# A change to a kernel

A Trainium2 kernel in Tile for eight cores. Each change is traced through the code before it is run; then its result is given, and at the end why.

## The inputs

From the reference program:

~~~python
kernel_name = 'mk_conv_attn_hybrid_d2_conv_nhwc384_0b9d5f'
~~~

The reference program's inputs, by name, type and shape, before any split over the cores:

~~~text
x: bfloat16 [8, 32, 32, 384]
L0_conv_qkv_w: bfloat16 [384, 1152]
L0_conv_qkv_b: bfloat16 [1152]
L0_conv_proj_w: bfloat16 [384, 384]
L0_conv_proj_b: bfloat16 [384]
L0_conv_rel_pos_h: bfloat16 [63, 64]
L0_conv_rel_pos_w: bfloat16 [63, 64]
L1_attn_Wq: bfloat16 [384, 384]
L1_attn_Wk: bfloat16 [384, 384]
L1_attn_Wv: bfloat16 [384, 384]
L1_attn_Wo: bfloat16 [384, 384]
L1_attn_bo: bfloat16 [384]
L1_ffn_c_fc_1: bfloat16 [1536, 32]
L1_ffn_c_fc_2: bfloat16 [1, 12]
L1_ffn_c_proj_1: bfloat16 [32, 1536]
L1_ffn_c_proj_2: bfloat16 [12, 1]
~~~

## The kernel

This version passes the check below.

~~~python
import numpy as np
from contextlib import ExitStack
from concourse import bass, mybir
from concourse.kernels.custom_comms.operand import get_peer_info
from concourse.libnrt import ArmIdentity
BF = mybir.dt.bfloat16
F32 = mybir.dt.float32
ACT = mybir.ActivationFunctionType
ALU = mybir.AluOpType
ET = mybir.EngineType
T = 1024
C = 384
NS = 8
NH = 6
SCALE = 0.125
def input_shard_spec():
    return {"x": (("core_a", "core_b", "hbm"), None, None, None)}
class Sched:
    def __init__(self, kinds):
        self.ops, self.kinds = [], kinds
        self.slots = {k: [0.0] * n for k, n in kinds.items()}
        self.held = {}
        self.nrel, self.relt = {}, {}
    def preheld(self, kind, idx, key):
        self.slots[kind][idx] = None
        self.held.setdefault(key, []).append((kind, idx))
    def op(self, eng, fn, deps=(), acq=(), rel=(), t=0.0, tbl=None):
        o = dict(eng=eng, fn=fn, deps=[d for d in deps if d is not None], acq=acq, rel=rel, t=t, tbl=tbl,
                 i=len(self.ops), end=None)
        self.ops.append(o)
        for r in rel:
            self.nrel[r] = self.nrel.get(r, 0) + 1
        return o
    def run(self, window=60.0):
        free, table = {}, None
        todo = list(self.ops)
        while todo:
            cands = []
            for o in todo:
                if any(d["end"] is None for d in o["deps"]):
                    continue
                t, ok = o["t"], True
                need = [kind for kind, _ in o["acq"]]
                for kind in set(need):
                    fr = sorted(x for x in self.slots[kind] if x is not None)
                    if len(fr) < need.count(kind):
                        ok = False
                        break
                    t = max(t, fr[need.count(kind) - 1])
                if not ok:
                    continue
                best = None
                for e, d in o["eng"].items():
                    st = t
                    for p in o["deps"]:
                        st = max(st, p["end"] + (180 if p["on"] != e else (0 if e in ("PE", "ACT") else 60)))
                    st = max(st, free.get(e, 0.0))
                    if o["tbl"] and e == "ACT" and table and table != o["tbl"]:
                        st += 1283
                    if best is None or st + d < best[0] + best[2]:
                        best = (st, e, d)
                cands.append((best[0], o, best))
                if len(cands) > 150:
                    break
            assert cands, "scheduler is stuck"
            lo = min(c[0] for c in cands)
            st, o, (_, e, d) = min((c for c in cands if c[0] <= lo + window), key=lambda c: c[1]["i"])
            for kind, key in o["acq"]:
                sl = self.slots[kind]
                i = min((j for j in range(len(sl)) if sl[j] is not None), key=lambda j: sl[j])
                sl[i] = None
                self.held.setdefault(key, []).insert(0, (kind, i))
            o["on"], o["end"] = e, st + d
            free[e] = st + d
            if o["tbl"] and e == "ACT":
                table = o["tbl"]
            o["fn"](e)
            for r in o["rel"]:
                self.nrel[r] -= 1
                self.relt[r] = max(self.relt.get(r, 0.0), o["end"])
                if self.nrel[r] == 0:
                    for kind, i in self.held[r]:
                        self.slots[kind][i] = self.relt[r] + 180
            todo.remove(o)
    def slot(self, key):
        return self.held[key][0][1]
def kernel(tc, ins, outs):
    nc = tc.nc
    out = outs[0]
    with ExitStack() as es:
        pool = lambda name, bufs=1, **kw: es.enter_context(tc.tile_pool(name=name, bufs=bufs, **kw))
        cst, per = pool("cst"), pool("per")
        psp = pool("psp", 1, space=bass.MemoryType.PSUM)
        cache = {}
        qk1 = per.tile([128, 3, 2, T], BF, name="qk1")
        ao = per.tile([128, NS, C], BF, name="ao")
        x1 = per.tile([128, NS, C], F32, name="x1")
        x_sb = per.tile([128, NS, C], BF, name="x_sb")
        rbuf = per.tile([128, 2, NS, NH], F32, name="rbuf")
        vaug = per.tile([128, NS, NH, 65], BF, name="vaug")
        aug = per.tile([128, 2, NH, T], BF, name="aug")
        qaug, kaug = aug[:, 0], aug[:, 1]
        misc = per.tile([128, 12288], BF, name="misc")
        xT = misc[:, 0:3072].rearrange("p (k t) -> p k t", k=3)
        xn1T = xT
        wqkv = misc[:, 3072:6528].rearrange("p (k n) -> p k n", k=3)
        fc1 = misc[:, 6528:6912].rearrange("p (f a) -> p f a", f=12)
        pj1 = misc[0:32, 6912:8448]
        gmat = misc[:, 8448:9600].rearrange("p (k n) -> p k n", k=3)
        evs = [aug[:, i].rearrange("p h t -> p (h t)").rearrange("p (r s f) -> p r s f", r=8, s=2) for i in range(2)]
        evs += [misc[:, i * 6144:(i + 1) * 6144].rearrange("p (r s f) -> p r s f", r=8, s=2) for i in range(2)]
        pT = [per.tile([128, NS, T], BF, name=f"pT{i}") for i in range(2)]
        p1 = [pT[i // 2][:, (i % 2) * 4:(i % 2) * 4 + 4, :].rearrange("p a b -> p (a b)")
              .rearrange("p (r n) -> p r n", r=2) for i in range(4)]
        aTb = [per.tile([128, 3, 128], BF, name=f"aT{i}") for i in range(4)]
        xnb = [per.tile([128, C], BF, name=f"xn{i}") for i in range(3)]
        tyb = [per.tile([128, 32, 12], F32, name=f"ty{i}") for i in range(2)]
        tob = [per.tile([128, 32, 12], F32, name=f"to{i}") for i in range(2)]
        hTb = [per.tile([128, 12, 256], BF, name=f"hT{i}") for i in range(2)]
        obs = [per.tile([128, 2, C], BF, name=f"ob{i}") for i in range(4)]
        xv = ins["x"][:, :, :, :].rearrange("b h w c -> (b h w) c").rearrange("(s p) c -> p s c", p=128)
        ident = cst.tile([128, 128], BF, name="ident")
        idn = np.eye(128, dtype=np.float32)
        ii = np.arange(C)
        gm = (ii[:, None] // 12 == ii[None, :] // 12).astype(np.float32)
        r, tok = np.arange(64), np.arange(T)
        oh = np.where(r[:, None] < 32, tok[None, :] // 32 == 31 - r[:, None],
                      tok[None, :] % 32 == 63 - r[:, None]).astype(np.float32)
        import ml_dtypes
        idn, gm, oh = (a.astype(ml_dtypes.bfloat16) for a in (idn, gm, oh))
        cid = nc.inline_tensor(idn, name="c_ident")
        cgm = nc.inline_tensor(gm, name="c_gmat")
        coh = nc.inline_tensor(oh, name="c_onehot")
        nc.sync.dma_start(out=x_sb[:, 0:4, :], in_=xv[:, 0:4, :])
        nc.scalar.dma_start(out=ident[:], in_=cid[:, :])
        nc.scalar.dma_start(out=x_sb[:, 4:8, :], in_=xv[:, 4:8, :])
        relhw = per.tile([63, 2, 2, 64], BF, name="relhw")
        qkb = per.tile([128, 3, 3], BF, name="qkb")
        nc.sync.dma_start(out=gmat[:], in_=cgm.rearrange("(k p) n -> p k n", p=128))
        wv_ = ins["L0_conv_qkv_w"].rearrange("(k p) n -> p k n", p=128)
        nc.sync.dma_start(out=wqkv[:, :, 0:2 * C], in_=wv_[:, :, 0:2 * C])
        with nc.allow_non_contiguous_dma(reason="small bias"):
            nc.sync.dma_start(out=qkb[:].rearrange("p w t -> p (w t)"),
                              in_=ins["L0_conv_qkv_b"].rearrange("(j p) -> p j", p=128))
        for i, nme in enumerate(("L0_conv_rel_pos_h", "L0_conv_rel_pos_w")):
            nc.sync.dma_start(out=relhw[:, i, :, :], in_=ins[nme][:, :].unsqueeze(1).to_broadcast([63, 2, 64]))
        kv = kaug.rearrange("p (h two) t -> p h two t", two=2)
        for par in range(2):
            rows = slice(64, 128) if par == 0 else slice(0, 64)
            for hh in ((0, 1), (1, 3)):
                nc.sync.dma_start(out=kv[rows, hh[0]:hh[1], par, :],
                                  in_=coh[:, :].unsqueeze(1).to_broadcast([64, hh[1] - hh[0], T]))
        def bcast(name, ap, n):
            t = cst.tile([128, n], BF, name="b_" + name)
            nc.sync.dma_start(out=t[:], in_=ap.unsqueeze(0).to_broadcast([128, n]))
            return t
        def load_w(name):
            t = cst.tile([128, 3, C], BF, name="w_" + name)
            nc.sync.dma_start(out=t[:], in_=ins[name].rearrange("(k p) n -> p k n", p=128))
            return t
        vb = bcast("vb", ins["L0_conv_qkv_b"][2 * C:3 * C], C)
        nc.sync.dma_start(out=wqkv[:, :, 2 * C:], in_=wv_[:, :, 2 * C:])
        pb = bcast("pb", ins["L0_conv_proj_b"][:], C)
        wp0 = load_w("L0_conv_proj_w")
        wq1 = load_w("L1_attn_Wq")
        wk1 = load_w("L1_attn_Wk")
        wv1 = load_w("L1_attn_Wv")
        wo1 = load_w("L1_attn_Wo")
        bo1 = bcast("bo", ins["L1_attn_bo"][:], C)
        c2 = bcast("c2", ins["L1_ffn_c_fc_2"].rearrange("a b -> (a b)"), 12)
        p2 = bcast("p2", ins["L1_ffn_c_proj_2"].rearrange("a b -> (a b)"), 12)
        nc.sync.dma_start(out=fc1[:], in_=ins["L1_ffn_c_fc_1"].rearrange("(f p) a -> p f a", p=128))
        nc.sync.dma_start(out=pj1[:], in_=ins["L1_ffn_c_proj_1"][:, :])
        es.enter_context(tc.manual_schedule(engines={ET.PE, ET.Activation, ET.DVE, ET.Pool}))
        mhalf = cst.tile([128, 8], F32, name="mhalf")
        nc.gpsimd.memset(mhalf[:], -0.5)
        nc.gpsimd.memset(vaug[:, :, :, 64:65], 1.0)
        nc.gpsimd.memset(misc[:, 9600:12288], 0.0)
        nc.gpsimd.memset(misc[32:64, 6912:8448], 0.0)
        nc.gpsimd.memset(misc[64:128, 6912:8448], 0.0)
        dummy = cst.tile([128, 1], F32, name="dummy")
        shift = cst.tile([128, 1], F32, name="shift")
        nc.gpsimd.memset(shift[:], -20.0)
        ones = cst.tile([128, 1], BF, name="ones")
        nc.gpsimd.memset(ones[:], 1.0)
        flall = cst.tile([1, 8, 16], F32, name="flall")
        flg = cst.tile([1, 16], F32, name="flg")
        flgi = cst.tile([1, 1], mybir.dt.int32, name="flgi")
        nmx = cst.tile([128, 128], F32, name="nmx")
        cmask = cst.tile([128, 128], BF, name="cmask")
        nc.gpsimd.memset(cmask[:], 0.0)
        nc.gpsimd.affine_select(out=cmask[:], in_=cmask[:], compare_op=ALU.is_ge, fill=-1e30, base=0,
                                pattern=[[-1, 128]], channel_multiplier=1)
        nc.scalar.activation(out=dummy[:], in_=mhalf[:, 0:1], func=ACT.Exp)
        def build(safe):
            S = Sched({"S": 2, "g": 4, "pT": 2, "p1": 4, "aT": 4, "xn": 3, "ty": 2, "to": 2, "hT": 2})
            ccs = ExitStack()
            op = S.op
            G = lambda key: [("g", key)]
            PT = {}
            def ps(kind, key, shape, dt):
                i = S.slot(key)
                shp = [128, 1024] if kind == "S" else [128, 512]
                t = psp.tile(shape, dt, name=f"{kind}{i}", tag=f"{kind}{i}")
                PT[key] = t
                return t
            def eng(e):
                return {"DVE": nc.vector, "Pool": nc.gpsimd}[e]
            def copy(e, o, i):
                if e == "ACT":
                    nc.scalar.copy(out=o, in_=i)
                else:
                    eng(e).tensor_copy(out=o, in_=i)
            def small(name, shape, dt=F32):
                if name not in cache:
                    cache[name] = cst.tile(shape, dt, name=name)
                return cache[name]
            st = small("st", [128, 3, 2, 6])
            nrm = {}
            bns = []
            for hf in range(2):
                for k in range(3):
                    key = ("tr", k, hf)
                    def f(e, k=k, hf=hf, key=key):
                        pt = ps("g", key, [128, 512], BF)
                        for j in range(4):
                            s = hf * 4 + j
                            nc.tensor.transpose(pt[:, j * 128:(j + 1) * 128], x_sb[:, s, k * 128:(k + 1) * 128], ident[:])
                    a = op({"PE": 430}, f, acq=G(key), t=3400.0 + 1100 * hf)
                    b = op({"ACT": 478}, lambda e, k=k, hf=hf, key=key: copy(e, xT[:, k, hf * 512:(hf + 1) * 512], PT[key][:]),
                           deps=[a], rel=[key])
                    bns.append(op({"DVE": 602}, lambda e, k=k, hf=hf: nc.vector.bn_stats(
                        out=st[:, k, hf, :], in_=xT[:, k, hf * 512:(hf + 1) * 512]), deps=[b]))
            mvx = small("mvx", [128, 3, 3])
            hi, lo = small("hi", [128, 3, 3], BF), small("lo", [128, 3, 3], BF)
            def f_agg(e):
                for k in range(3):
                    nc.vector.bn_aggr(out=mvx[:, k, 0:2], in_=st[:, k, :, :].rearrange("p a b -> p (a b)"))
                nc.vector.tensor_mul(mvx[:, :, 2], mvx[:, :, 0], mvx[:, :, 0])
                nc.vector.tensor_copy(out=hi[:], in_=mvx[:])
                nc.vector.tensor_tensor(out=lo[:], in0=mvx[:], in1=hi[:], op=ALU.subtract)
            agg = op({"DVE": 900}, f_agg, deps=bns)
            def warmup(name, n, cols, deps):
                if safe:
                    return None
                def f(e):
                    pt = ps("S", name, [128, 1024], F32)
                    for j in range(n):
                        nc.tensor.matmul(pt[:, 0:cols], lhsT=xT[:, 0, 0:128], rhs=xT[:, 0, 0:cols], start=True, stop=True)
                a = op({"PE": n * cols / 1.2}, f, deps=deps, acq=[("S", name)])
                op({"ACT": 70}, lambda e: nc.scalar.copy(out=dummy[:], in_=PT[name][:, 0:1]), deps=[a], rel=[name])
                return a
            w0 = warmup("warm0", 5, 512, bns[4:5])
            def f_gst(e):
                gst = ps("g", "gst", [128, 3, 3], F32)
                for m in range(3):
                    ks = [k for k in range(3) if abs(k - m) < 2]
                    mms = [(k, q) for q in (hi, lo) for k in ks]
                    for n, (k, q) in enumerate(mms):
                        nc.tensor.matmul(gst[:, m, :], lhsT=gmat[:, k, m * 128:(m + 1) * 128], rhs=q[:, k, :],
                                         start=(n == 0), stop=(n == len(mms) - 1))
            gst_ = op({"PE": 350}, f_gst, deps=[agg], acq=G("gst"))
            gs = small("gs", [128, 3])
            gv = small("gv", [128, 3])
            gu = small("gu", [128, 3])
            def f_gs(e):
                g = PT["gst"]
                nc.vector.tensor_scalar(out=gs[:], in0=g[:, :, 0], scalar1=1.0 / 12, scalar2=None, op0=ALU.mult)
                nc.vector.reduce_sum(out=gv[:], in_=g[:, :, 1:3], axis=mybir.AxisListType.X)
                nc.vector.tensor_mul(gu[:], gs[:], gs[:])
                nc.vector.scalar_tensor_tensor(out=gv[:], in0=gv[:], scalar=1.0 / 12, in1=gu[:], op0=ALU.mult,
                                               op1=ALU.subtract)
                nc.vector.tensor_scalar(out=gv[:], in0=gv[:], scalar1=0.0, scalar2=1e-5, op0=ALU.max, op1=ALU.add)
            a = op({"DVE": 700}, f_gs, deps=[gst_], rel=["gst"])
            a = op({"Pool": 824}, lambda e: nc.gpsimd.tensor_tensor(out=gv[:], in0=gv[:], in1=mhalf[:, 0:3], op=ALU.pow),
                   deps=[a])
            warmup("warm1", 4, 512, [gst_])
            for hf in range(2):
                for k in range(3):
                    def f(e, k=k, hf=hf):
                        v = xT[:, k, hf * 512:(hf + 1) * 512]
                        eng(e).tensor_scalar(out=v, in0=v, scalar1=gs[:, k:k + 1], scalar2=gv[:, k:k + 1],
                                             op0=ALU.subtract, op1=ALU.mult)
                    nrm[k, hf] = op({"DVE": 320}, f, deps=[a])
            nh = lambda hf: [nrm[k, hf] for k in range(3)]
            relT = small("relT", [128, 2, 63], BF)
            bqk = small("bqk", [128, 2, 3])
            rt = []
            for i in () if safe else range(2):
                def f(e, i=i):
                    pt = ps("g", ("rt", i), [128, 64], BF)
                    nc.tensor.transpose(pt[:, 0:63], relhw[:, i, :, :].rearrange("p a c -> p (a c)"), ident[0:63, 0:63])
                a = op({"PE": 60}, f, acq=G(("rt", i)), t=6500.0)
                rt.append(op({"ACT": 110}, lambda e, i=i: copy(e, relT[:, i, :], PT["rt", i][:, 0:63]),
                             deps=[a], rel=[("rt", i)]))
            def f_bq(e):
                nc.gpsimd.tensor_copy(out=bqk[:], in_=qkb[:, 0:2, :])
                nc.gpsimd.tensor_scalar(out=bqk[:, 1, :], in0=bqk[:, 1, :], scalar1=SCALE, scalar2=None, op0=ALU.mult)
            bq = None if safe else op({"Pool": 300}, f_bq, t=7000.0)
            QE = {}
            def qk0(hp, w, hf):
                fs = slice(hf * 512, (hf + 1) * 512)
                key = ("qk", hp, w, hf)
                def f(e):
                    p = ps("g", key, [128, 512], F32)
                    for k in range(3):
                        nc.tensor.matmul(p[:], lhsT=wqkv[:, k, w * C + hp * 128:w * C + (hp + 1) * 128],
                                         rhs=xT[:, k, fs], start=(k == 0), stop=(k == 2))
                a = op({"PE": 800}, f, deps=nh(hf), acq=G(key))
                dst = qaug if w == 0 else kaug
                sc = 1.0 if w == 0 else SCALE
                def g(e):
                    for par in range(2):
                        rr = slice(64 * par, 64 * par + 64)
                        o, i, b = dst[rr, 2 * hp + par, fs], PT[key][rr], bqk[rr, w, hp:hp + 1]
                        if e == "ACT":
                            nc.scalar.activation(out=o, in_=i, func=ACT.Identity, bias=b, scale=sc)
                        else:
                            nc.vector.tensor_scalar(out=o, in0=i, scalar1=sc, scalar2=b, op0=ALU.mult, op1=ALU.add)
                opts = {"DVE": 1316, "ACT": 1142} if hp == 0 else {"DVE": 1316}
                QE[hp, w, hf] = op(opts, g, deps=[a, bq], rel=[key])
            RE = {}
            def rel0(hp, hf, mid=None):
                keys = [("rel", hp, hf, par) for par in range(2)]
                prev, b0 = [], hf * 512
                for half in range(2):
                    def f(e, half=half):
                        if half == 0:
                            for k in keys:
                                ps("g", k, [128, 512], F32)
                        for i in range(16):
                            for par in range(2):
                                rows = slice(64 * par, 64 * par + 64)
                                q = qaug[rows, 2 * hp + par, :]
                                p0 = 64 * (1 - par)
                                t = PT[keys[par]]
                                if i % 2 == 0:
                                    h = 8 * half + i // 2
                                    cs = slice(h * 32, h * 32 + 32)
                                    nc.tensor.matmul(t[p0:p0 + 32, cs], lhsT=relT[rows, 0, hf * 16 + h:hf * 16 + h + 32],
                                                     rhs=q[:, b0 + h * 32:b0 + h * 32 + 32])
                                w = 16 * half + i
                                nc.tensor.matmul(t[p0 + 32:p0 + 64, bass.ds(w, 16, step=32)],
                                                 lhsT=relT[rows, 1, w:w + 32], rhs=q[:, bass.ds(b0 + w, 16, step=32)])
                    deps = [QE[hp, 0, hf]] + rt
                    acq = [("g", k) for k in keys] if half == 0 else ()
                    if half and mid:
                        mid()
                    prev = [op({"PE": 640}, f, deps=deps + prev, acq=acq)]
                for par in range(2):
                    def g(e, par=par):
                        p0 = 64 * (1 - par)
                        copy(e, qaug[p0:p0 + 64, 2 * hp + par, b0:b0 + 512], PT[keys[par]][p0:p0 + 64, :])
                    opts = {"DVE": 598, "ACT": 478} if hp == 0 else {"DVE": 598}
                    RE[2 * hp + par, hf] = op(opts, g, deps=prev, rel=[keys[par]])
            VE = {}
            def v0(s):
                key = ("v0", s)
                def f(e):
                    p = ps("g", key, [128, C], F32)
                    for k in range(3):
                        nc.tensor.matmul(p[:], lhsT=xT[:, k, s * 128:(s + 1) * 128], rhs=wqkv[:, k, 2 * C:],
                                         start=(k == 0), stop=(k == 2))
                a = op({"PE": 600}, f, deps=nh(s // 4), acq=G(key))
                VE[s] = op({"DVE": 469}, lambda e: nc.vector.tensor_tensor(
                    out=vaug[:, s, :, 0:64], in0=PT[key][:].rearrange("p (h d) -> p h d", h=NH),
                    in1=vb[:].rearrange("p (h d) -> p h d", h=NH), op=ALU.add), deps=[a], rel=[key])
            EX = {}
            def s0(h, kt):
                key = ("s0", h, kt)
                def f(e):
                    p = ps("S", key, [128, T], F32)
                    for hf in range(2):
                        nc.tensor.matmul(p[:, hf * 512:(hf + 1) * 512], lhsT=kaug[:, h, kt * 128:(kt + 1) * 128],
                                         rhs=qaug[:, h, hf * 512:(hf + 1) * 512], start=True, stop=True)
                deps = [QE[h // 2, w, hf] for w in range(2) for hf in range(2)] + [RE[h, hf] for hf in range(2)]
                a = op({"PE": 540}, f, deps=deps, acq=[("S", key)])
                EX[h, kt] = op({"ACT": 920}, lambda e: nc.scalar.activation(
                    out=pT[S.slot(("pT", h))][:, kt, :], in_=PT[key][:], func=ACT.Exp,
                    bias=shift[:, 0:1]), deps=[a, EX.get((h, 0))],
                    acq=[("pT", ("pT", h))] if kt == 0 else (), rel=[key], tbl="exp")
            NM = [0]
            def pack(src, n, scale, prev, first, dst, slotkey, key):
                j = NM[0]
                NM[0] += 1
                pk_ = ("hT", key)
                nm = nmx[:, j:j + 1]
                def fmax(e):
                    nc.vector.reduce_max(out=nm, in_=PT[key][:, 0:n * 128], axis=mybir.AxisListType.X)
                    nc.vector.tensor_scalar(out=nm, in0=nm, scalar1=-scale, scalar2=None, op0=ALU.mult)
                a = op({"DVE": 1300}, fmax, deps=prev)
                def fexp(e):
                    p = hTb[S.slot(pk_)][:].rearrange("p a b -> p (a b)")
                    nc.scalar.activation(out=p[:, 0:n * 128], in_=PT[key][:, 0:n * 128], func=ACT.Exp, bias=nm,
                                         scale=scale)
                a = op({"ACT": 920}, fexp, deps=[a], acq=[("hT", pk_)], rel=[key], tbl="exp")
                kg = [("pk", key, q) for q in range((n + 3) // 4)]
                def ftr(e):
                    p = hTb[S.slot(pk_)][:].rearrange("p a b -> p (a b)")
                    for q, k_ in enumerate(kg):
                        pt = ps("g", k_, [128, 512], BF)
                        for i in range(4 * q, min(n, 4 * q + 4)):
                            nc.tensor.transpose(pt[:, (i % 4) * 128:(i % 4 + 1) * 128], p[:, i * 128:(i + 1) * 128],
                                                ident[:])
                a = op({"PE": 600}, ftr, deps=[a], acq=[("g", k_) for k_ in kg], rel=[pk_])
                def fcp(e):
                    for i in range(n):
                        nc.vector.tensor_copy(out=dst(i), in_=PT[kg[i // 4]][:, (i % 4) * 128:(i % 4 + 1) * 128])
                return op({"DVE": 150 * n}, fcp, deps=[a, first], acq=[slotkey] if first is None else (), rel=kg)
            def s0_safe(h, s):
                key = ("ss", h, s)
                def f(e):
                    p = ps("S", key, [128, T], F32)
                    for hf in range(2):
                        nc.tensor.matmul(p[:, hf * 512:(hf + 1) * 512], lhsT=qaug[:, h, s * 128:(s + 1) * 128],
                                         rhs=kaug[:, h, hf * 512:(hf + 1) * 512], start=True, stop=True)
                deps = [QE[h // 2, w, hf] for w in range(2) for hf in range(2)] + [RE[h, hf] for hf in range(2)]
                a = op({"PE": 540}, f, deps=deps, acq=[("S", key)])
                EX[h, s] = pack(None, NS, 1.0, [a], EX.get((h, 0)),
                                lambda kt: pT[S.slot(("pT", h))][:, kt, s * 128:(s + 1) * 128],
                                ("pT", ("pT", h)), key)
            PN = {}
            def pv0(h, s):
                g, j = divmod(s, 4)
                key = ("po", h, g)
                def f(e):
                    if j == 0:
                        ps("g", key, [128, 4, 65], F32)
                    pt = pT[S.slot(("pT", h))]
                    for kt in range(NS):
                        nc.tensor.matmul(PT[key][:, j, :], lhsT=pt[:, kt, s * 128:(s + 1) * 128], rhs=vaug[:, kt, h, :],
                                         start=(kt == 0), stop=(kt == NS - 1))
                deps = [EX[h, kt] for kt in range(NS)] + [VE[i] for i in range(NS)] + ([PN[h, s - 1]] if j else [])
                rel = [("pT", h)]
                PN[h, s] = op({"PE": 270}, f, deps=deps, acq=G(key) if j == 0 else (), rel=rel)
                if j == 3:
                    def n(e):
                        po = PT[key]
                        rz = rbuf[:, 0, g * 4:(g + 1) * 4, h:h + 1]
                        nc.vector.reciprocal(rz, po[:, :, 64:65])
                        nc.vector.tensor_tensor(out=ao[:, g * 4:(g + 1) * 4, h * 64:(h + 1) * 64], in0=po[:, :, 0:64],
                                                in1=rz.to_broadcast([128, 4, 64]), op=ALU.mult)
                    PN[h, "n", g] = op({"DVE": 560}, n, deps=[PN[h, s]], rel=[key])
            fc1T = small("fc1T", [32, 12, 128], BF)
            pj1T = small("pj1T", [128, 12, 32], BF)
            PREP = []
            def prep(g):
                if safe:
                    return
                key = ("prep", g)
                if g < 3:
                    def f(e):
                        pt = ps("g", key, [32, 512], BF)
                        for j in range(4):
                            nc.tensor.transpose(pt[:, j * 128:(j + 1) * 128], fc1[:, g * 4 + j, :], ident[:])
                    o = lambda: fc1T[:, g * 4:(g + 1) * 4, :].rearrange("p a b -> p (a b)")
                else:
                    def f(e):
                        pt = ps("g", key, [128, 12 * 32], BF)
                        for i in range(12):
                            nc.tensor.transpose(pt[:, i * 32:(i + 1) * 32], pj1[:, i * 128:(i + 1) * 128], ident[0:32, 0:32])
                    o = lambda: pj1T[:].rearrange("p a b -> p (a b)")
                a = op({"PE": 300}, f, acq=G(key), t=25000.0)
                PREP.append(op({"DVE": 330}, lambda e: copy(e, o(), PT[key][:]), deps=[a], rel=[key]))
            qk0(0, 0, 0)
            qk0(0, 0, 1)
            rel0(0, 0, lambda: qk0(0, 1, 0))
            v0(0)
            rel0(0, 1, lambda: qk0(0, 1, 1))
            v0(1)
            X1 = {}
            for h in range(NH):
                hp, par = divmod(h, 2)
                for kt in range(NS):
                    (s0_safe if safe else s0)(h, kt)
                    if h == 0 and kt < 6:
                        v0(kt + 2)
                    if h > 0:
                        pv0(h - 1, kt)
                    if par == 0 and hp < 2 and kt in (1, 3, 5, 7):
                        qk0(hp + 1, *divmod((kt - 1) // 2, 2))
                    if par == 1 and hp < 2 and kt in (0, 3):
                        rel0(hp + 1, kt // 3)
                    if h == 4 and kt % 2 == 0:
                        prep(kt // 2)
                    if h == 2:
                        X1[kt] = op({"Pool": 864}, lambda e, s=kt: nc.gpsimd.tensor_tensor(
                            out=x1[:, s, :], in0=x_sb[:, s, :], in1=pb[:], op=ALU.add), t=15000.0)
            for s in range(NS):
                pv0(NH - 1, s)
            def tpose(src, deps, name, dst=None, dkeys=()):
                key = ("t", name)
                def f(e):
                    pt = ps("g", key, [128, 3, 128], BF)
                    for k in range(3):
                        nc.tensor.transpose(pt[:, k, :], src(k), ident[:])
                a = op({"PE": 230}, f, deps=deps, acq=G(key), rel=dkeys)
                return op({"ACT": 371, "DVE": 280}, lambda e: copy(e, dst(), PT[key][:]), deps=[a], rel=[key],
                          acq=[("aT", ("aT", name))] if dst is None else ())
            def tao(s, deps, name):
                key, k2 = ("t", name), ("aT", name)
                def f(e):
                    pt = ps("g", key, [128, 3, 128], BF)
                    for k in range(3):
                        nc.tensor.transpose(pt[:, k, :], ao[:, s, k * 128:(k + 1) * 128], ident[:])
                a = op({"PE": 230}, f, deps=deps, acq=G(key))
                return op({"ACT": 371, "DVE": 280}, lambda e: copy(e, aTb[S.slot(k2)][:], PT[key][:]), deps=[a],
                          acq=[("aT", k2)], rel=[key])
            def proj(s, wt, deps, name):
                key, k2 = ("pj", name), ("aT", name)
                def f(e):
                    p = ps("g", key, [128, C], F32)
                    for k in range(3):
                        nc.tensor.matmul(p[:], lhsT=aTb[S.slot(k2)][:, k, :], rhs=wt[:, k, :], start=(k == 0), stop=(k == 2))
                a = op({"PE": 600}, f, deps=deps, acq=G(key), rel=[k2])
                return op({"DVE": 469}, lambda e: nc.vector.tensor_tensor(
                    out=x1[:, s, :], in0=PT[key][:], in1=x1[:, s, :], op=ALU.add), deps=[a], rel=[key])
            def ln_stats(s, dep, name):
                mvs, stt, rs = small("mv" + name, [128, 2]), small("st" + name, [128, 6]), small("rs" + name, [128, 1])
                def f(e):
                    nc.vector.bn_stats(out=stt[:], in_=x1[:, s, :])
                    nc.vector.bn_aggr(out=mvs[:], in_=stt[:])
                a = op({"DVE": 700}, f, deps=[dep])
                def g(e):
                    nc.gpsimd.tensor_scalar(out=rs[:], in0=mvs[:, 1:2], scalar1=1e-5, scalar2=None, op0=ALU.add)
                    nc.gpsimd.tensor_tensor(out=rs[:], in0=rs[:], in1=mhalf[:, 0:1], op=ALU.pow)
                return mvs, rs, a, op({"Pool": 780}, g, deps=[a])
            TX, QK, V1, BO = {}, {}, {}, {}
            def a_unit(s):
                g = s // 4
                a = tao(s, [PN[h, "n", g] for h in range(NH)], f"a{s}")
                a = proj(s, wp0, [a, X1[s]], f"a{s}")
                mvs, rs, b, c = ln_stats(s, a, f"1_{s}")
                k2 = ("xn", s)
                def f(e):
                    nc.vector.tensor_scalar(out=xnb[S.slot(k2)][:], in0=x1[:, s, :], scalar1=mvs[:, 0:1],
                                            scalar2=rs[:, 0:1], op0=ALU.subtract, op1=ALU.mult)
                d = op({"DVE": 400}, f, deps=[c], acq=[("xn", k2)])
                BO[s] = op({"Pool": 864}, lambda e: nc.gpsimd.tensor_tensor(out=x1[:, s, :], in0=x1[:, s, :], in1=bo1[:],
                                                                          op=ALU.add), deps=[d])
                key = ("tx", s)
                def f2(e):
                    pt = ps("g", key, [128, 3, 128], BF)
                    for k in range(3):
                        nc.tensor.transpose(pt[:, k, :], xnb[S.slot(k2)][:, k * 128:(k + 1) * 128], ident[:])
                a = op({"PE": 230}, f2, deps=[d], acq=G(key), rel=[k2])
                TX[s] = op({"ACT": 371, "DVE": 280}, lambda e: copy(e, xn1T[:, :, s * 128:(s + 1) * 128], PT[key][:]),
                           deps=[a], rel=[key])
            def qkv1(c):
                ts = slice(c * 256, (c + 1) * 256)
                for hp in range(3):
                    key = ("q1", c, hp)
                    def f(e, hp=hp, key=key):
                        p = ps("g", key, [128, 2, 256], F32)
                        for w, wt in enumerate((wq1, wk1)):
                            for k in range(3):
                                nc.tensor.matmul(p[:, w, :], lhsT=wt[:, k, hp * 128:(hp + 1) * 128], rhs=xn1T[:, k, ts],
                                                 start=(k == 0), stop=(k == 2))
                    a = op({"PE": 800}, f, deps=[TX[2 * c], TX[2 * c + 1]], acq=G(key))
                    QK[c, hp] = op({"ACT": 478, "DVE": 598}, lambda e, hp=hp, key=key: copy(e, qk1[:, hp, :, ts], PT[key][:]),
                                   deps=[a], rel=[key])
                for s in (2 * c, 2 * c + 1):
                    key = ("v1", s)
                    def f(e, s=s, key=key):
                        p = ps("g", key, [128, C], F32)
                        for k in range(3):
                            nc.tensor.matmul(p[:], lhsT=xn1T[:, k, s * 128:(s + 1) * 128], rhs=wv1[:, k, :],
                                             start=(k == 0), stop=(k == 2))
                    a = op({"PE": 600}, f, deps=[TX[s]], acq=G(key))
                    V1[s] = op({"ACT": 371, "DVE": 469}, lambda e, s=s, key=key: copy(
                        e, vaug[:, s, :, 0:64], PT[key][:].rearrange("p (h d) -> p h d", h=NH)),
                        deps=[a, PN[NH - 1, 7]], rel=[key])
            N1, EXL = {}, {}
            def attn1(c, hp):
                pk = ("p1", c, hp)
                nk = 2 * c + 2
                exs = []
                if safe:
                    NM[0] = 0
                    for par in range(2):
                        for i in range(2):
                            s = 2 * c + i
                            key = ("s1s", s, hp, par)
                            def f(e, s=s, par=par, key=key):
                                p = ps("S", key, [128, T], F32)
                                pr = slice(64 * par, 64 * par + 64)
                                w = (s + 1) * 128
                                for b in range(0, w, 512):
                                    e_ = min(w, b + 512)
                                    dg = e_ == w
                                    nc.tensor.matmul(p[:, b:e_], lhsT=qk1[pr, hp, 0, s * 128:(s + 1) * 128],
                                                     rhs=qk1[pr, hp, 1, b:e_], start=True, stop=not dg)
                                    if dg:
                                        nc.tensor.matmul(p[:, w - 128:w], lhsT=ident[:], rhs=cmask[:], start=False,
                                                         stop=True)
                            a = op({"PE": 700}, f, deps=[QK[j, hp] for j in range(c + 1)], acq=[("S", key)])
                            def dst(kt, i=i, par=par):
                                off = kt * 256 + (128 if (i == 1 and kt < 2 * c + 1) else 0)
                                return p1[S.slot(pk)][:, par, off:off + 128]
                            exs.append(pack(None, s + 1, SCALE, [a], exs[0] if exs else None, dst, ("p1", pk), key))
                for j in () if safe else range(c + 1):
                    key = ("s1", c, hp, j)
                    last = j == c
                    w = 384 if last else 512
                    def f(e, j=j, key=key, last=last):
                        p = ps("S", key, [128, 2, 512], F32)
                        for i in range(2):
                            kt = 2 * j + i
                            n, q0 = (128, c * 256 + 128) if last and i == 1 else (256, c * 256)
                            for par in range(2):
                                pr = slice(64 * par, 64 * par + 64)
                                nc.tensor.matmul(p[:, par, i * 256:i * 256 + n],
                                                 lhsT=qk1[pr, hp, 1, kt * 128:(kt + 1) * 128],
                                                 rhs=qk1[pr, hp, 0, q0:q0 + n], start=True, stop=True)
                    a = op({"PE": 340}, f, deps=[QK[c, hp], QK[j, hp]], acq=[("S", key)])
                    exs.append(op({"ACT": 920 if not last else 710}, lambda e, j=j, key=key, w=w: nc.scalar.activation(
                        out=p1[S.slot(pk)][:, :, j * 512:j * 512 + w], in_=PT[key][:, :, 0:w], func=ACT.Exp, scale=SCALE),
                        deps=[a] + exs[:1], acq=[("p1", pk)] if j == 0 else (), rel=[key], tbl="exp"))
                def fm(e):
                    for par in range(2):
                        dg = p1[S.slot(pk)][:, par, c * 512:c * 512 + 512].rearrange("p (a b) -> p a b", a=2)[:, :, 0:128]
                        nc.gpsimd.affine_select(out=dg, in_=dg, compare_op=ALU.is_ge, fill=0.0, base=0,
                                                pattern=[[0, 2], [1, 128]], channel_multiplier=-1)
                m = None if safe else op({"Pool": 720}, fm, deps=exs[-1:])
                key = ("po1", c, hp)
                def fp(e, first, lo, hi):
                    if first:
                        ps("g", key, [128, 2, 2, 65], F32)
                    po, pt = PT[key], p1[S.slot(pk)]
                    for par in range(2):
                        for i in range(2):
                            n = 2 * c + i + 1
                            for kt in range(lo, min(n, hi)):
                                off = kt * 256 + (128 if (i == 1 and kt < 2 * c + 1) else 0)
                                nc.tensor.matmul(po[:, i, par, :], lhsT=pt[:, par, off:off + 128],
                                                 rhs=vaug[:, kt, 2 * hp + par, :], start=first and (par, i, kt) == (0, 0, 0),
                                                 stop=(par, i, kt) == (1, 1, nk - 1))
                vd = [V1[s] for s in range(nk)]
                if c:
                    a = op({"PE": 34 * 8 * c}, lambda e: fp(e, True, 0, 2 * c), deps=(exs if safe else exs[:-1]) + vd, acq=G(key))
                    a = op({"PE": 204}, lambda e: fp(e, False, 2 * c, nk), deps=[a, m], rel=[pk])
                else:
                    a = op({"PE": 204}, lambda e: fp(e, True, 0, nk), deps=[m] + exs + vd, acq=G(key), rel=[pk])
                EXL[c, hp] = exs[-1]
                def fn(e):
                    po = PT[key]
                    rz = rbuf[:, 1, 2 * c:2 * c + 2, 2 * hp:2 * hp + 2]
                    nc.vector.reciprocal(rz, po[:, :, :, 64])
                    nc.vector.tensor_tensor(
                        out=ao[:, 2 * c:2 * c + 2, hp * 128:(hp + 1) * 128].rearrange("p s (a d) -> p s a d", a=2),
                        in0=po[:, :, :, 0:64], in1=rz.unsqueeze(3).to_broadcast([128, 2, 2, 64]), op=ALU.mult)
                N1[c, hp] = op({"DVE": 560}, fn, deps=[a], rel=[key])
            c2s = small("c2s", [128, 1])
            wok = small("wok", [128, 3, 32], BF)
            wokf = small("wokf", [128, 3, 32])
            YP = {}
            def wk(k):
                if safe:
                    return
                ky = ("ty", "w", k)
                a = op({"Pool": 864}, lambda e: nc.gpsimd.tensor_tensor(
                    out=tyb[S.slot(ky)][:], in0=wo1[:, k, :].rearrange("p (a b) -> p a b", b=12),
                    in1=c2[:].unsqueeze(1).to_broadcast([128, 32, 12]), op=ALU.mult), acq=[("ty", ky)], t=30000.0)
                a = op({"DVE": 469}, lambda e: nc.vector.reduce_sum(
                    out=wokf[:, k, :], in_=tyb[S.slot(ky)][:], axis=mybir.AxisListType.X), deps=[a], rel=[ky])
                YP["w", k] = op({"Pool": 150}, lambda e: nc.gpsimd.tensor_copy(out=wok[:, k, :], in_=wokf[:, k, :]), deps=[a])
            def y_pre(s):
                ky = ("ty", s)
                y = small(f"y{s}", [128, 32])
                ym = op({"Pool": 864, "DVE": 469}, lambda e: eng(e).tensor_tensor(
                    out=tyb[S.slot(ky)][:], in0=x1[:, s, :].rearrange("p (a b) -> p a b", b=12),
                    in1=c2[:].unsqueeze(1).to_broadcast([128, 32, 12]), op=ALU.mult), deps=[BO[s]], acq=[("ty", ky)])
                YP[s] = op({"DVE": 469}, lambda e: nc.vector.reduce_sum(out=y[:], in_=tyb[S.slot(ky)][:],
                                                                     axis=mybir.AxisListType.X), deps=[ym], rel=[ky])
                YP["t", s] = y
            C2S = None if safe else op({"DVE": 90}, lambda e: nc.vector.reduce_sum(out=c2s[:], in_=c2[:], axis=mybir.AxisListType.X), t=16000.0)
            ov = out.rearrange("r h w c -> r (h w) c")
            CC, FIRST, SENT, FINS = [], 0, [], []
            PA = {ArmIdentity(k, n=128).logical: ArmIdentity(k, n=128).pa for k in range(128)}
            HD = lambda c: [EXL[2, 2]] if c < 2 else [EXL[3, 2]]
            def ffn(c):
                ybs, yops = [], []
                for s in (2 * c, 2 * c + 1):
                    a = tao(s, [N1[c, hp] for hp in range(3)], f"d{s}")
                    key, k2 = ("pj", f"d{s}"), ("aT", f"d{s}")
                    kq = ("yq", s)
                    y, mc = YP["t", s], small(f"mc{s}", [128, 1])
                    def f(e, key=key, kq=kq, k2=k2):
                        p = ps("g", key, [128, C], F32)
                        q = ps("g", kq, [128, 32], F32)
                        for k in range(3):
                            nc.tensor.matmul(p[:], lhsT=aTb[S.slot(k2)][:, k, :], rhs=wo1[:, k, :],
                                             start=(k == 0), stop=(k == 2))
                        for k in range(3):
                            nc.tensor.matmul(q[:], lhsT=aTb[S.slot(k2)][:, k, :], rhs=wok[:, k, :],
                                             start=(k == 0), stop=(k == 2))
                    a = op({"PE": 680}, f, deps=[a, BO[s]] + [YP.get(("w", k)) for k in range(3)], acq=[("g", key), ("g", kq)],
                           rel=[k2])
                    yq = op({"DVE": 110}, lambda e, y=y, kq=kq: nc.vector.tensor_tensor(
                        out=y[:], in0=PT[kq][:], in1=y[:], op=ALU.add), deps=[a, YP[s]], rel=[kq])
                    a = op({"DVE": 469}, lambda e, s=s, key=key: nc.vector.tensor_tensor(
                        out=x1[:, s, :], in0=PT[key][:], in1=x1[:, s, :], op=ALU.add), deps=[a, YP[s]], rel=[key])
                    mvs, rs, b, r_ = ln_stats(s, a, f"2_{s}")
                    yb = small(f"yb{s}", [128, 32], BF)
                    def f(e, y=y, mc=mc, rs=rs, yb=yb, mvs=mvs):
                        nc.vector.tensor_mul(mc[:], mvs[:, 0:1], c2s[:])
                        nc.vector.tensor_scalar(out=yb[:], in0=y[:], scalar1=mc[:, 0:1], scalar2=rs[:, 0:1],
                                                op0=ALU.subtract, op1=ALU.mult)
                    yops.append(op({"DVE": 340}, f, deps=[yq, r_, C2S]))
                    ybs.append(yb)
                key = ("ty", "p", c)
                yT = small(f"yT{c}", [32, 256], BF)
                def f(e, key=key):
                    pt = ps("g", key, [32, 256], BF)
                    for i in range(2):
                        nc.tensor.transpose(pt[:, i * 128:(i + 1) * 128], ybs[i][:], ident[:])
                a = op({"PE": 140}, f, deps=yops, acq=G(key))
                yt = op({"DVE": 200}, lambda e, key=key: copy(e, yT[:], PT[key][:]), deps=[a], rel=[key])
                kh = ("hT", c)
                hs = []
                for g in range(3):
                    key = ("h", c, g)
                    def f(e, g=g, key=key):
                        ph = ps("S", key, [128, 4, 256], F32)
                        for j in range(4):
                            nc.tensor.matmul(ph[:, j, :], lhsT=fc1T[:, g * 4 + j, :], rhs=yT[:], start=True, stop=True)
                    a = op({"PE": 540}, f, deps=[yt] + PREP + HD(c), acq=[("S", key)])
                    hs.append(op({"ACT": 920}, lambda e, g=g, key=key: nc.scalar.activation(
                        out=hTb[S.slot(kh)][:, g * 4:(g + 1) * 4, :], in_=PT[key][:], func=ACT.Gelu), deps=[a] + hs[:1],
                        acq=[("hT", kh)] if g == 0 else (), rel=[key], tbl="gelu"))
                fin = []
                for i in range(2):
                    s = 2 * c + i
                    key, kt_ = ("z", s), ("to", s)
                    z = small(f"z{s}", [128, 32])
                    def f(e, i=i, key=key):
                        pz = ps("g", key, [128, 32], F32)
                        for q in range(12):
                            nc.tensor.matmul(pz[:], lhsT=hTb[S.slot(kh)][:, q, i * 128:(i + 1) * 128], rhs=pj1T[:, q, :],
                                             start=(q == 0), stop=(q == 11))
                    a = op({"PE": 310}, f, deps=hs, acq=G(key), rel=[kh])
                    a = op({"DVE": 100, "ACT": 90}, lambda e, z=z, key=key: copy(e, z[:], PT[key][:]), deps=[a], rel=[key])
                    a = op({"Pool": 864, "DVE": 469}, lambda e, z=z, kt_=kt_: eng(e).tensor_tensor(
                        out=tob[S.slot(kt_)][:], in0=z[:].unsqueeze(2).to_broadcast([128, 32, 12]),
                        in1=p2[:].unsqueeze(1).to_broadcast([128, 32, 12]), op=ALU.mult), deps=[a], acq=[("to", kt_)])
                    fin.append(op({"Pool": 864, "DVE": 469}, lambda e, s=s, i=i, kt_=kt_: eng(e).tensor_tensor(
                        out=obs[c][:, i, :], in0=tob[S.slot(kt_)][:].rearrange("p a b -> p (a b)"), in1=x1[:, s, :],
                        op=ALU.add), deps=[a], rel=[kt_]))
                def f(e):
                    ev = evs[c]
                    if not CC:
                        CC.append(ccs.enter_context(tc.collective(
                            replica_groups=[list(range(8))], shared_outs=evs + [flall[:]], sems=5)))
                    cc = CC[0]
                    recv = cc.sems[c]
                    for arm in tc.SwitchCoreId([ET.Pool], n=128):
                        rank = arm.logical % 8
                        base = arm.logical - rank
                        if rank:
                            to = get_peer_info(arm.pa, PA[base])
                            cc.remote_dma(ev[:, rank], obs[c][:], remote_sem=recv, pid=to.peer_pid,
                                          routing_id=to.peer_routing_id, dma_engine_mask=to.peer_dma_mask)
                        else:
                            total = sum(get_peer_info(PA[base + q], arm.pa).peer_dma_mask.bit_count()
                                        for q in range(1, 8))
                            if c == FIRST:
                                cc.wait_entry_barrier(synchronizes=[ev])
                            cc.wait_inc(recv, total, acquire=[ev])
                    for i in range(2):
                        r0 = c * 256 + i * 128
                        nc.sync.dma_start(out=ov[0, r0:r0 + 128, :], in_=obs[c][:, i, :])
                        for lo, hi in ((1, 4), (4, 8)):
                            nc.sync.dma_start(
                                out=ov[lo:hi, r0:r0 + 128, :].rearrange("r p c -> p r c"),
                                in_=ev[:, lo:hi, i, :])
                SENT.append(op({"Pool": 100}, f, deps=fin))
                FINS.extend(fin)
            for k in range(3):
                wk(k)
            for i in range(4):
                S.preheld("p1", i, ("pT", 4 + i // 2))
            for c in range(4):
                a_unit(2 * c)
                a_unit(2 * c + 1)
                qkv1(c)
                for hp in range(3):
                    attn1(c, hp)
                for s in (2 * c, 2 * c + 1):
                    y_pre(s)
            for c in range(4):
                ffn(c)
            if not safe:
                fl = small("fl", [128, 2, 96])
                flr, flb = small("flr", [128, 1]), small("flb", [128, 1], BF)
                def f(e):
                    rb = rbuf[:].rearrange("p a s h -> p (a s h)")
                    nc.vector.tensor_scalar(out=fl[:, 0, :], in0=rb, scalar1=1e-30, scalar2=None, op0=ALU.is_ge)
                    nc.vector.scalar_tensor_tensor(out=fl[:, 1, :], in0=rb, scalar=1e25, in1=fl[:, 0, :], op0=ALU.is_le,
                                                   op1=ALU.mult)
                    nc.vector.tensor_reduce(out=flr[:], in_=fl[:, 1, :], axis=mybir.AxisListType.X, op=ALU.min)
                    nc.vector.tensor_copy(out=flb[:], in_=flr[:])
                a = op({"DVE": 800}, f, deps=[N1[c, hp] for c in range(4) for hp in range(3)])
                def f(e):
                    p = ps("g", "flag", [1, 1], F32)
                    nc.tensor.matmul(p[:], lhsT=flb[:], rhs=ones[:], start=True, stop=True)
                a = op({"PE": 60}, f, deps=[a], acq=G("flag"))
                a = op({"DVE": 80}, lambda e: nc.vector.tensor_scalar(
                    out=flg[:], in0=PT["flag"][:].to_broadcast([1, 16]), scalar1=1.0, scalar2=None, op0=ALU.mult),
                    deps=[a], rel=["flag"])
                def f(e):
                    inc = CC[0].remote_dma_broadcast_einops(flall[:], flg[:], remote_sem=CC[0].sems[4],
                                                            repeat="R p f -> S p R f")
                    CC[0].wait_inc(CC[0].sems[4], inc, acquire=[flall[:]])
                a = op({"Pool": 110}, f, deps=[a] + SENT[:1])
                def f(e):
                    flm = small("flm", [1, 1])
                    nc.vector.tensor_reduce(out=flm[:], in_=flall[:, :, 0], axis=mybir.AxisListType.X, op=ALU.min)
                    nc.vector.tensor_scalar(out=flm[:], in0=flm[:], scalar1=127.5, scalar2=None, op0=ALU.is_lt)
                    nc.vector.tensor_copy(out=flgi[:], in_=flm[:])
                op({"DVE": 400}, f, deps=[a] + FINS, t=0.0)
            S.run()
            ccs.close()
        build(False)
        bad = nc.values_load(flgi[0:1, 0:1], min_val=0, max_val=1)
        with tc.If(bad == 1):
            nc.sync.dma_start(out=gmat[:], in_=cgm.rearrange("(k p) n -> p k n", p=128))
            nc.sync.dma_start(out=wqkv[:], in_=wv_)
            for par in range(2):
                rows = slice(64, 128) if par == 0 else slice(0, 64)
                nc.sync.dma_start(out=kv[rows, :, par, :], in_=coh[:, :].unsqueeze(1).to_broadcast([64, 3, T]))
            build(True)
~~~

## The check

Each version is built for the chip and then run in the instruction-level simulator with its race detector on. The run must end, and the outputs must be finite and agree with the reference within bounds. A version can fail by a data race, a semaphore race, a deadlock, NaN or inf, wrong values, a read of memory that it has not written, or a refusal by the build. The simulator fills memory that was never written with NaN and refuses most reads of bytes that still belong to an earlier tile. Tile gives a tile its slot at its first write; tiles of one tag take their slots in the order in which the code first writes them, while other ready work may be reordered; a deadlock over slots is found when the kernel is built. The race detector takes semaphore waits and drains, with what follows from them, as order. Queue order serves between TensorE's matmuls and transposes, except in the row-tile case below; on another engine it does not order a compute instruction's write after an earlier compute instruction's read, whatever the distance. It also counts as data races, when nothing orders them, two engines on one PSUM bank and 32-partition quadrant, reads included; two matmuls from different row tiles of one tiling mode into one bank and quadrant; and two Pool instructions in which different Q7 cores both read or both write the same 16 partitions, the cores being counted from each operand's start partition. A wait on an engine's compute instruction covers its earlier compute instructions. Most reads of SBUF or PSUM bytes last written under another tensor's name are refused, padding included.

## Change 1, to the kernel above

~~~diff
--- before.py
+++ after.py
@@ -180,7 +180,7 @@
         nc.gpsimd.memset(misc[64:128, 6912:8448], 0.0)
         dummy = cst.tile([128, 1], F32, name="dummy")
         shift = cst.tile([128, 1], F32, name="shift")
-        nc.gpsimd.memset(shift[:], -20.0)
+        nc.gpsimd.memset(shift[:], -40.0)
         ones = cst.tile([128, 1], BF, name="ones")
         nc.gpsimd.memset(ones[:], 1.0)
         flall = cst.tile([1, 8, 16], F32, name="flall")
~~~

### Trace

1. The diff has one hunk: `nc.gpsimd.memset(shift[:], -20.0)` becomes `nc.gpsimd.memset(shift[:], -40.0)`. It touches the constant tile `shift`, [128, 1] F32, in pool `cst`. Shape, dtype, engine and position are unchanged. No pool tag, semaphore, PSUM bank or index is altered.

2. Who writes and reads `shift`? The memset on Pool is the only writer, and it precedes `build(False)`. The reader is in `s0`: `func=ACT.Exp, bias=shift[:, 0:1]`. That runs for h = 0..5 and kt = 0..7, so 48 ACTIVATEs read it. The tile has its own name and is never rewritten, and Tile orders the Pool write before the Activation reads, as it did with the other constant. `s0_safe` uses `bias=nm` through `pack`, and `attn1` has an Exp without a bias in the normal path, so neither reads `shift`. Dependencies are therefore identical.

3. Does the constant enter the static schedule? `Sched.run` uses the durations, such as `{"ACT": 920}`, the dependencies, the slots and the like, never the constant. The instruction stream emitted is the same, with the same waits, slots and PSUM placement. Races and deadlocks have nothing new to arise from.

4. What arithmetic changes? For head h and key tile kt, `pT[...][:, kt, :]` gets exp(s - 40) where it had exp(s - 20). Every weight of a head is scaled by e^-20, about 2.1e-9. For s = 0 the weight is 4.2e-18, where it was 2.1e-9. The tile is BF, whose exponent range is that of F32, so 4.2e-18 is far from the normal limit near 1.2e-38. An underflow needs s - 40 below about -87, so s below -47; beside a row with ordinary scores such an entry contributes nothing visible.

5. Does the scale cancel? `pv0` accumulates `lhsT=pt[:, kt, ...]` with `rhs=vaug[:, kt, h, :]` over kt = 0..7, and column 64 of `vaug` is 1.0 from the memset. So `po[:, :, 64:65]` is Z = sum exp(s - 40), and `po[:, :, 0:64]` carries the same factor. `nc.vector.reciprocal(rz, po[:, :, 64:65])` and the multiply into `ao` cancel it. With 1024 keys and s near 0, Z is about 4.4e-15 and 1/Z about 2.3e14, both ordinary in F32. Numerators of about 1e-15 are also ordinary. The relative rounding of bf16 does not depend on the magnitude here.

6. Can the flag now fire? `rbuf[:, 0]` holds 1/Z, and the test is `scalar1=1e-30 ... is_ge` together with `scalar=1e25 ... is_le`. The upper bound needs Z at least 1e-25, or log Z at least -57.6. With the new shift, a row's log-sum-exp of s must be at least -17.6, where -37.6 sufficed before. With 1024 keys adding 6.9, uniform scores near -24.5 would be needed to trip it. The lower bound allows log Z up to 69, so the sum may rise to 109 instead of 89. `rbuf[:, 1]` comes from layer 1 and is unaffected.

7. If a row did trip, what follows? `flg` counts partitions that are good; `is_lt` 127.5 gives `bad` = 1, and `tc.If(bad == 1)` reloads `gmat`, `wqkv` and the one-hot part of `kaug`, then runs `build(True)`. That path subtracts each row's maximum with `nm` and does not use `shift`. A trip leads to a recomputation with a row maximum, not to a wrong output. Infinity in the first pass would need Z near 1e-38, with log-sum-exp near -48. The input magnitudes are not printed, so the exact margin cannot be formed. Layer 0 queries and keys come from normalised `xT`, with keys scaled by 0.125 and the relative terms added through the one-hot rows, which makes whole rows near -24 implausible.

8. Is the table evaluation sensitive at -40? The Trainium skill describes Exp as a cubic per binade segment of the biased input, with a relative error budget; a bias is applied in one fused multiply-add. An input near -40 has fp32 spacing of 3.8e-6, so the subtraction adds a relative error of only about that size, well under bf16 rounding.

9. Weighing: no structure changed, and the new factor cancels between numerator and Z. The riskiest access is the ACTIVATE reading `bias=shift[:, 0:1]`, with Z shrunk by 2e-9; it is closed by `nc.vector.reciprocal(rz, po[:, :, 64:65])`, and the 1e25 guard lies about ten decades above the typical 1/Z. The forecast is that the version passes.

Verdict before the run: it passes the check (chance of passing: 94 in 100).

### Result

The version passed the check.

## Why change 1 passed

A near version produced NaN or inf:

~~~text
concourse.bass_interp.WorkerFailure: Worker process crashed during simulation: 1 (exit code 1), 2 (exit code 1), 3 (exit code 1), 4 (exit code 1), 5 (exit code 1), 6 (exit code 1), 7 (exit code 1), 8 (exit code 1)
Worker 1 raised bass_rust.NonfiniteError: dt.float32@S0_634_set:[[1024, 128], [1, 1024]]_acted has 815 nonfinite elements, 0.621795654296875%
(The other workers' errors are in this exception's `raised`, and on stderr.)
~~~

From that version to this one:

~~~diff
--- before.py
+++ after.py
@@ -181,5 +181,5 @@
         dummy = cst.tile([128, 1], F32, name="dummy")
         shift = cst.tile([128, 1], F32, name="shift")
-        nc.gpsimd.memset(shift[:], 60.0)
+        nc.gpsimd.memset(shift[:], -40.0)
         ones = cst.tile([128, 1], BF, name="ones")
         nc.gpsimd.memset(ones[:], 1.0)
~~~

The edit moves one constant, the Exp bias in `s0`: `bias=shift[:, 0:1]`. A common shift cancels, because `vaug` column 64 is 1.0, so Z carries the same factor as the numerators and `nc.vector.reciprocal(rz, po[:, :, 64:65])` removes it. What the shift must do is keep the largest exp(s + shift) below the F32 and BF limit and each row's Z clear of underflow; a single small entry may vanish.

The near version stored 60.0. There exp overflows once s passes about 28.7, since F32 ends near e^88.7. Its message reports a [128, 1024] `S0` activation output with 815 of 131072 elements nonfinite (0.622%), likely the Exp of `s0`, the only reader of `shift`. So some scores do exceed about 28.7. With -40.0 overflow needs s near 128.7, further away than the 108.7 of -20.0.

The risk of -40.0 lies on the other side: a row whose log-sum-exp falls below about -17.6 trips the 1e25 test, and one whose Z underflows makes the reciprocal inf. The simulator raises on such an inf in the first pass, so the `tc.If(bad == 1)` fallback cannot hide that. A trip without inf would only run `build(True)`, which subtracts row maxima. The pass shows no such inf; whether the fallback ran is not printed. These rules come from the code and the message.

On a chip. No chip run of this version is shown, and a pass in the simulator leaves that open.

The trace in hindsight. The forecast was right. Steps 5 and 6 decided it: the factor cancels between numerator and Z, and the guard's bounds were computed for both ends. Recounted: 6 × 8 = 48 reads of `shift`; e^-20 is 2.06e-9; 1024 × 4.25e-18 is 4.35e-15, with reciprocal 2.3e14; ln 1e25 is 57.6, giving -17.6 after the shift and -24.5 for uniform scores; the upper end 69 + 40 is 109. No count is false, but step 7 is incomplete: it says that infinity in the first pass would need Z near 1e-38, and leaves out an overflow of the Exp itself, which with -40.0 needs s near 128.7.

Step 5's "s near 0" and step 7's "implausible" were guesses about the inputs. The near version's message shows scores above about 28.7, and the pass settles that no Exp result or reciprocal was nonfinite with -40.0.

To carry over. When a constant softmax shift changes, check that it cancels in the normaliser, then bound exp(s + shift) at both ends: overflow for the largest score, and a vanishing row sum before the reciprocal. A later fallback does not excuse an inf from the Exp, since the simulator raises where it arises.
